# A change to a kernel

A Trainium2 kernel in Tile. Each change is traced through the code before it is run; then its result is given, and at the end why.

## The kernel

This version passes the check below. Parts that the changes do not touch are left out, as marked.

~~~python
from contextlib import ExitStack
import concourse.bass as bass
import concourse.tile as tile
from concourse import mybir
from concourse.masks import make_causal_mask, make_identity
from concourse._compat import with_exitstack
F32 = mybir.dt.float32
AF = mybir.ActivationFunctionType
ALU = mybir.AluOpType
AX = mybir.AxisListType
PSUM = bass.MemoryType.PSUM
P = 128
SIZES = (4,) * 8
NH = 16
DK = 16
MASKED = -1e30
LN_EPS = 1e-5
@with_exitstack
def decoder_layer(ctx: ExitStack, tc: tile.TileContext, a: dict, out: bass.AP):
    nc = tc.nc
    x, cx = a["x"], a["ctx_1024"]
    B, S, D = x.shape
    SK = cx.shape[1]
    NE, NS, _ = a["L0_ffn_slot_embeds"].shape
    HID = a["L0_ffn_w1"].shape[2]
    ND = D // P
    NHC = HID // P
    NG = len(SIZES)
    assert sum(SIZES) == B
    FIRST = [sum(SIZES[:g]) for g in range(NG)]
    WHERE = [(g, b) for g in range(NG) for b in range(SIZES[g])]
    GM = max(SIZES)
    NTM = GM * S
    HPC = P // DK
    HG = 4
    NQ = 4
    KC = [(k, min(P, SK - k)) for k in range(0, SK, P)]
    NKF = SK // P
    QUADS = [(c, r) for c in range(ND) for r in range(2)]
    NXP = 2
    QB, QN = 32, S // 4
    SQ = 4 * QB
    NKB = -(-SK // P)
    def pool(name, bufs, **kw):
        return ctx.enter_context(tc.tile_pool(name=name, bufs=bufs, **kw))
    const = pool("const", 1)
    stat = pool("stat", 4)
    dram = pool("dram", 3, space=bass.MemoryType.DRAM)
    ps_s = pool("ps_s", 1, space=PSUM)
    ps_m = pool("ps_m", 2, space=PSUM)
    ps_b = pool("ps_b", 2, space=PSUM)
    xpool = pool("xpool", 3)
    one = pool("one", 1)
    two = pool("two", 2)
    spool = pool("spool", 2)
    wpool = pool("expw", 1)
    ltp = pool("ltp", 1)
    ep = pool("ep", 2)
    wk = pool("wk", 2)
    COL, PIPE, HOP, LOAD = 0.00084, 0.25, 0.15, 1.28
    pe = {"t": 0.0, "slow": 1.25}
    waiting = {e: [] for e in ("DVE", "ACT", "POOL", "SP")}
    idle_from = {"DVE": 0.0, "ACT": 3.0, "POOL": 5.0, "SP": 0.0}
    tables = {"now": None, "gelus": 0}
    NEAR, FAR = 1.4, 0.4
    transfers = {"free": 0.0}
    class Mark:
        end = None
        def over(self):
            self.end = pe["t"]
    class Buf:
        def __init__(self, make=None, prev=None, before=(), ap=None, root=None, psum=False):
            self.make, self.prev, self.before, self.ap, self.root = make, prev, before, ap, root
            self.psum = psum
            self.writes, self.uses = [], []
        def get(self):
            if self.root is not None:
                return self.root.get()
            if self.ap is None:
                assert self.prev is None or self.prev.ap is not None
                self.ap = self.make()
            return self.ap
        def may(self):
            r = self.root or self
            return r.ap is not None or r.prev is None or r.prev.ap is not None
        def part(self):
            return Buf(root=self, before=self.before)
        def used(self, by):
            self.uses.append(by)
            if self.root is not None:
                self.root.uses.append(by)
        def written(self, by):
            self.writes.append(by)
            if self.root is not None:
                self.root.writes.append(by)
            self.used(by)
        def kept(self):
            m = Mark()
            self.used(m)
            return m
        def again(self):
            return Buf(ap=self.ap, before=self.uses)
    class Ring:
        def __init__(self, pool_, shape, name, bufs, psum=False):
            self.pool, self.shape, self.name, self.bufs = pool_, shape, name, bufs
            self.psum, self.past = psum, []
        def tile(self, name):
            return self.pool.tile(self.shape, F32, tag=self.name, name=name, bufs=self.bufs)
        def due(self, n=1):
            k = len(self.past) - self.bufs
            return [u for i in range(n) if 0 <= k + i < len(self.past) for u in self.past[k + i].uses]
        def new(self, name=None):
            k = len(self.past) - self.bufs
            b = Buf(
                make=lambda: self.tile(name or self.name), prev=self.past[-1] if self.past else None,
                before=self.past[k].uses if k >= 0 else (), psum=self.psum,
            )
            self.past.append(b)
            return b
    class Kept(Ring):
        def __init__(self, tiles, psum=False):
            Ring.__init__(self, None, None, None, len(tiles), psum)
            self.tiles, self.first = tiles, []
        def new(self, name=None):
            k = len(self.past)
            before = self.past[k - self.bufs].uses if k >= self.bufs else self.first
            self.past.append(Buf(ap=self.tiles[k % self.bufs], before=before, psum=self.psum))
            return self.past[-1]
    class Job:
        def __init__(self, dur, moves, emit, deps, writes, table, prio):
            self.dur, self.moves, self.emit, self.deps = dur, moves, emit, deps
            self.writes, self.table, self.prio = writes, table, prio
            self.end = self.ready = None
        def when(self):
            if self.ready is None:
                t = ends(self.deps + [u for b in self.writes for u in b.before])
                if t is None or not all(b.may() or b.prev in self.writes for b in self.writes):
                    return None
                self.ready = t + HOP
            return self.ready
    def ends(items):
        t = 0.0
        for i in items:
            e = i if isinstance(i, float) else i.end
            if e is None:
                return None
            t = max(t, e)
        return t
    def job(engine, dur, emit, reads=(), writes=(), table=None, prio=1, moves=0.0):
        deps = []
        for b in reads:
            if b.psum and not b.writes:
                b.written(pe["t"] + PIPE)
            deps += b.writes
        for b in writes:
            deps += b.uses
        j = Job(dur, moves, emit, deps, writes, table, prio)
        for b in reads:
            b.used(j)
        for b in writes:
            b.written(j)
        waiting[engine].append(j)
        return j
    def vec(dur, emit, reads, writes, **kw):
        return job("DVE", dur, emit, reads, writes, **kw)
    def act(dur, emit, reads, writes, **kw):
        return job("ACT", dur, emit, reads, writes, **kw)
    def gps(dur, emit, reads, writes, **kw):
        return job("POOL", dur, emit, reads, writes, **kw)
    def choice(engine):
        best = None
        for k, j in enumerate(waiting[engine]):
            w = j.when()
            if w is None or (j.table == "exp" and 0 < tables["gelus"] < NHC):
                continue
            s = max(idle_from[engine], w, 0.0)
            if engine == "SP" and j.prio > 1:
                s = max(s, transfers["free"] - NEAR)
            switch = LOAD if j.table and j.table != tables["now"] else 0.0
            key = (s + switch, j.prio, k)
            if best is None or key < best[0]:
                best = key, s, switch, j
        return best
    def run():
        while True:
# ... lines 186 to 191 left out
            waiting[e].remove(j)
            j.emit()
            if j.table:
                tables["now"] = j.table
# ... lines 196 to 198 left out
            j.end = s + switch + j.dur
            if j.moves:
                transfers["free"] = max(s + NEAR, transfers["free"]) + j.moves
                j.end = transfers["free"] + FAR
    def advance(*times):
        nxt = run()
        ahead = [t for t in (*times, nxt) if t is not None and t > pe["t"]]
        assert ahead, "nothing left that could go on"
        pe["t"] = min(ahead)
    def hold(items, fill=None):
        while True:
            run()
            t = ends(items)
            if t is not None and (t == 0.0 or t + HOP <= pe["t"]):
                return
            if fill is None or not fill():
                advance(None if t is None else t + HOP)
    def spend(cols, passes, share):
        pe["t"] += passes * (COL * cols / share + (0.012 if share > 1 else 0.0)) * pe["slow"]
    def size(ap):
        n = 1
        for d in ap.shape[1:]:
            n *= d
        return n
    def matmul(out, lhsT, rhs, share=1, **kw):
        nc.tensor.matmul(out, lhsT=lhsT, rhs=rhs, **kw)
        spend(max(size(rhs), size(lhsT) if share == 1 else 0), 2, share)
    def transpose(out, in_, identity):
        nc.tensor.transpose(out, in_, identity)
        spend(size(identity), 1, 1)
    class Banks(Ring):
        def __init__(self, pools, past=()):
            Ring.__init__(self, None, None, None, 2 * len(pools), psum=True)
            self.pools, self.past = pools, list(past)
        def tile(self, name):
            p, tag = self.pools[(len(self.past) - 1) % len(self.pools)]
            return p.tile([P, 512], F32, tag=tag, name=name)
    at = {}
    rings = {
        "small": Banks([(ps_m, "mm"), (ps_b, "big")]), "big": None,
        "pairs": Kept(
            [ps_s.tile([P, 2, 512], F32, tag=f"sc{i}", name=f"sc{i}") for i in range(2)], psum=True
        ),
    }
    def bank(name, ring="small", fill=None):
        hold(rings[ring].due(), fill)
        b = rings[ring].new(name)
        b.get()
        return b
    class Need:
        def __init__(self, *reads, banks=1, pairs=0, room=0, exps=None, when=None, t=0.0):
            self.reads, self.banks, self.pairs, self.room = reads, banks, pairs, room
            self.exps, self.when, self.t, self.seq = exps, when, t, 0
        def time(self):
            items = [w for b in self.reads for w in b.writes]
            if self.banks:
                items += rings["small"].due(self.banks)
            if self.pairs:
                items += rings["pairs"].due(self.pairs)
            if self.room:
                items += R["hT"].due(self.room)
            t = ends(items)
            return None if t is None else max(t + HOP, self.t)
    def free(when):
        return Need(banks=0, when=when)
    class Steps:
        def __init__(self, it, seq=None):
            self.it, self.need, self.result, self.seq = it, Need(banks=0), None, seq
        def blocked(self):
            return self.it is None or (self.need.when is not None and not self.need.when())
        def time(self):
            return None if self.blocked() else self.need.time()
        def fits(self):
            t = self.time()
            return t is not None and t <= pe["t"]
        def step(self):
            reads = self.need.reads
            try:
                self.need = next(self.it)
                self.need.seq = at.get(self.seq, 0)
            except StopIteration as end:
                self.it, self.result = None, end.value
            for b in reads:
                b.used(pe["t"])
    def drive(goal, *streams):
        while goal.it:
            run()
            ready = [s for s in streams if s.fits()]
            if ready:
                min(ready, key=lambda s: s.need.seq).step()
            else:
                advance(*(s.time() for s in streams))
        return goal.result
    ident = const.tile([P, P], F32, name="ident")
    make_identity(nc, ident)
    mhalf = const.tile([P, NE], F32, name="mhalf")
    nc.gpsimd.memset(mhalf, -0.5)
    NB1 = NE * NHC
    NROW = NB1 + 4 * ND
    gg = const.tile([P, ND], F32, name="gg")
    BQ, BK, NGM, SGM = NB1, NB1 + ND, NB1 + 2 * ND, NB1 + 3 * ND
    half = const.tile([P, 2], F32, name="half")
    qhalf = const.tile([P, 2], F32, name="qhalf")
    bvB = const.tile([P, D], F32, name="bvB")
    boB = const.tile([P, D], F32, name="boB")
    rope = const.tile([P, 2, 2, S], F32, name="rope")
    causal = const.tile([S, S], F32, name="causal")
    ones = const.tile([S, P], F32, name="ones")
    def fixed(shape, name):
        return Buf(ap=const.tile(shape, F32, name=name))
    cols = fixed([P, NROW], "cols")
    snT = fixed([P, ND, NE * NS], "snT")
    vpad = const.tile([P, len(KC), NH, 32], F32, name="vpad")
    vals = [Buf(ap=vpad[:, i]) for i in range(len(KC))]
    spad = fixed([S, NH, 32], "spad")
    wT = {}
    raws = {}
    def ring(pool_, shape, name, bufs):
        return Ring(pool_, shape, name, bufs)
    R = {
        "bnst": ring(stat, [S, 6], "bnst", 4), "bnmv": ring(stat, [S, 2], "bnmv", 4),
        "ve": ring(stat, [S, 1], "ve", 4), "rstd": ring(stat, [S, 1], "rstd", 4),
        "q": ring(stat, [S, 1], "q", 4), "r": ring(stat, [S, 1], "r", 4),
        "sm": ring(stat, [P, GM], "sm", 4), "ri": ring(stat, [P, GM], "ri", 4),
        "cnm": ring(stat, [S, GM], "cnm", 2), "cs": ring(stat, [S, GM], "cs", 2),
        "xnmax": ring(stat, [P, 2], "xnmax", 4),
        "x": ring(xpool, [S, GM, D], "x", 3),
        "p": Kept([const.tile([P, NH, P], F32, name="p")]), "ropeu": ring(one, [P, 4 * S], "ropeu", 1),
        "oT": ring(one, [P, ND, S], "oT", 1), "xoT": ring(one, [P, ND, S], "xoT", 1),
        "ctxT": ring(one, [P, ND, SK], "ctxT", 1), "xnT": ring(one, [P, ND, NTM], "xnT", 1),
        "nmB": ring(one, [P, NTM], "nmB", 2),
        "xh": ring(two, [S, D], "xh", 2), "xhT": ring(two, [P, ND, S], "xhT", 3),
        "wide": ring(two, [P, NH, DK], "wide", 2), "rb": ring(two, [P, ND * S], "rb", 2),
        "ropet": ring(two, [P, 4 * S], "ropet", 2), "rotk": ring(two, [P, ND, 2, S], "rotk", 2),
        "st": ring(two, [P, 4, HPC, QB], "st", 1),
        "sd": ring(dram, [P, 4 * HPC * QB], "sd", 3),
        "pT": ring(two, [P, 4, HPC, QB], "pT", 2), "ctx": ring(two, [P, len(KC), D], "ctx", 1),
        "kT": ring(two, [P, ND, SK], "kT", 2), "xqT": Kept(
            [const.tile([P, ND, 2, SQ], F32, name=f"xqT{i}") for i in range(2)]
        ),
        "xt": ring(two, [P, 4, NKB, HG, QB], "xt", 1),
        "xd": ring(dram, [P, 4 * NKB * HG * QB], "xd", 4),
        "xpT": ring(two, [P, 4, NKB, HG, QB], "xpT", NXP),
        "sums": ring(spool, [S, NH], "sums", 2), "nmax": ring(spool, [S, NH], "nmax", 2),
        "rinv": ring(spool, [S, NH], "rinv", 2), "xrinv": ring(spool, [P, HPC], "xrinv", 2),
        "xsums": ring(spool, [P, ND, NQ, 2], "xsums", 2),
        "lt": Kept(
            [ltp.tile([P, 2, NTM], F32, name=f"lt{i}") for i in range(NE // 2)]
        ),
        "xn": ring(ep, [S, GM, D], "xn", 2), "mx": ring(ep, [P, NE, GM], "mx", 2),
        "cinv": ring(ep, [S, GM], "cinv", 2),
        "w1": ring(wpool, [P, ND, HID], "w1", 1), "w2": ring(wpool, [P, NHC, D], "w2", 1),
        "b2": ring(wpool, [P, D], "b2", 2),
        "hT": ring(wk, [P, GM * NS], "hT", NHC), "diag": ring(wk, [S, GM, S], "diag", 1),
        "dT": Kept([const.tile([P, GM, P], F32, name=f"dT{i}") for i in range(2)]),
        "dt": ring(wk, [P, 4, GM, QB], "dt", 1), "dd": ring(dram, [P, 4 * GM * QB], "dd", 2),
        "cT": ring(wk, [P, NTM], "cT", 3),
        "disp": ring(wk, [P, 4, GM, QB], "disp", 2), "slT": ring(wk, [P, ND, GM * NS], "slT", 1),
        "eo": ring(wk, [P, 2, D], "eo", 2),
    }
    spare = const.tile([1, 1], F32, name="spare")
    def warm(table):
        if tables["now"] != table:
            f = AF.Exp if table == "exp" else AF.Gelu
            act(0.2, lambda: nc.scalar.activation(spare, mhalf[:1, :1], f), [], [], table=table, prio=2)
    def padded(t):
        return t.rearrange("k (m r) (u d) -> k m (r u) d", r=2, d=DK)[:, :, 0::3, :]
    def pairs(t):
        return t.rearrange("k (m r d) -> k m r d", r=2, d=DK)
    def load_raw(queue, nm, at):
        raw = R["hT"].new(f"raw{nm}")
        v = raw.get().rearrange("p (c d) -> p c d", c=ND)
        queue.dma_start(out=v, in_=a[f"L0_attn_{nm}"].rearrange("(c p) d -> p c d", p=P))
        raw.written(at)
        raws[nm] = raw
    def load_cross(nm, at):
        w = wT["x" + nm] = fixed([P, ND, D], f"xw{nm}")
        nc.sync.dma_start(out=w.ap, in_=a[f"L0_xattn_{nm}"].rearrange("(c p) o -> p c o", p=P))
        w.written(at)
    def turn_raw(nm):
        raw = raws.pop(nm)
        v = raw.get().rearrange("p (c d) -> p c d", c=ND)
        ps = bank(f"ps{nm}")
        pv = ps.get().rearrange("p (c o) -> p c o", c=ND)
        for oc in range(ND):
            for dc in range(ND):
                transpose(
                    pv[:, dc, oc * P : (oc + 1) * P], v[:, oc, dc * P : (dc + 1) * P], ident
                )
        wT[nm] = fixed([P, ND, D], f"wT{nm}")
        vec(0.69, lambda: nc.vector.tensor_copy(wT[nm].ap, pv), [ps], [wT[nm]], prio=0)
    def load_constants():
        load_raw(nc.scalar, "Wk", 5.0)
        load_raw(nc.scalar, "Wq", 6.5)
        nc.scalar.dma_start(out=rope, in_=a["rope"].rearrange("p (m f) n -> p m f n", f=2))
        load_raw(nc.sync, "Wv", 9.0)
        load_cross("Wk", 10.0)
        rows = R["hT"].new("rows")
        for r0, src in (
            (BQ, a["L0_xattn_bq"].rearrange("(c p) -> c p", p=P)),
            (BK, a["L0_xattn_bk"].rearrange("(c p) -> c p", p=P)),
            (0, a["L0_ffn_b1"].rearrange("e (c p) -> (e c) p", p=P)),
            (NGM, a["L0_ffn_norm_gamma"].rearrange("(c p) -> c p", p=P)),
            (SGM, a["L0_ffn_slot_norm_gamma"].rearrange("(c p) -> c p", p=P)),
        ):
            nc.sync.dma_start(out=rows.get()[r0 : r0 + src.shape[0], :P], in_=src)
        rows.written(13.0)
        load_raw(nc.sync, "Wo", 14.0)
        load_cross("Wv", 15.0)
        nc.sync.dma_start(out=bvB, in_=a["L0_xattn_bv"].partition_broadcast(P))
        nc.sync.dma_start(out=boB, in_=a["L0_xattn_bo"].partition_broadcast(P))
        load_cross("Wq", 17.5)
        load_cross("Wo", 18.5)
        se = R["w1"].new("se")
        return rows, se
    def load_slots(se):
        job(
            "SP", 0.4,
            lambda: nc.sync.dma_start(
                out=rows_of(se), in_=a["L0_ffn_slot_embeds"].rearrange("e s d -> s e d")
            ),
            [], [se], moves=4.8,
        ).deps.append(18.0)
    def make_constants():
        hmask = stat.tile([P, HPC], F32, name="hmask", bufs=1)
        nc.gpsimd.memset(hmask, 1.0)
        for base, cm, step in ((0, 1, -DK), (DK - 1, -1, DK)):
            nc.gpsimd.affine_select(
                out=hmask, in_=hmask, compare_op=ALU.is_ge, fill=0.0,
                base=base, pattern=[[step, HPC]], channel_multiplier=cm,
            )
        make_causal_mask(nc, causal, mask_val=MASKED)
        nc.gpsimd.memset(ones, 1.0)
        def halves():
            nc.vector.tensor_reduce(
                half, hmask.rearrange("p (g r) -> p r g", r=2), axis=AX.X, op=ALU.add
            )
            nc.vector.tensor_scalar(qhalf, half, float(DK) ** -0.5, None, ALU.mult)
        vec(0.4, halves, [], [], prio=3)
# ... lines 438 to 455 left out
    def turn_rows(rows):
        ps = bank("ps_cols")
        transpose(ps.get()[:, :NROW], rows.get()[:NROW, :P], ident[:NROW, :NROW])
        def take():
            nc.vector.tensor_copy(cols.ap, ps.get()[:, :NROW])
            nc.vector.tensor_tensor(
                gg, cols.ap[:, NGM : NGM + ND], cols.ap[:, SGM : SGM + ND], ALU.mult
            )
        vec(0.35, take, [ps], [cols], prio=0)
    def rows_of(se):
        return se.get().rearrange("p c (e d) -> p (c e) d", d=D)
    slots_kept = []
    def slots(se):
        n2 = Buf(ap=stat.tile([P, NE], F32, name="n2", bufs=1))
        rn = Buf(ap=stat.tile([P, NE], F32, name="rn", bufs=1))
        for e in range(NE):
            sq = R["eo"].new("sq")
            act(
                0.55,
                lambda e=e, sq=sq: nc.scalar.activation(
# ... lines 476 to 492 left out
        for dc in range(ND):
            for e0 in range(0, NE, 4):
                yield Need(*parts[e0 : e0 + 4], cols)
                ps = bank("ps_sn")
                for e in range(e0, e0 + 4):
                    transpose(
                        ps.get()[:, (e - e0) * NS : (e - e0 + 1) * NS],
                        rows_of(se)[:, e, dc * P : (dc + 1) * P],
                        ident,
                    )
                vec(
# ... lines 504 to 512 left out
    def load_x(g):
        if g < NG and g not in xs:
            t = xs[g] = R["x"].new("x")
            n, f = SIZES[g], FIRST[g]
            j = job(
                "SP", 0.4,
                lambda: nc.sync.dma_start(
                    out=t.get()[:, :n], in_=x[f : f + n].rearrange("b n d -> n b d")
                ),
                [], [t], moves=4.0,
            )
            for i in range(n):
# ... lines 525 to 527 left out
    def residual(b):
        g, i = WHERE[b]
        return xs[g].get()[:, i, :]
# ... lines 531 to 545 left out
    def transposed(xh, at, write, dst):
        ps = bank("ps_xhT")
        for dc in range(ND):
            transpose(
                ps.get()[:, dc * S : (dc + 1) * S], at()[:, dc * P : (dc + 1) * P], ident[:S, :S]
            )
        act(
            0.32,
            lambda: nc.scalar.copy(
                write(), ps.get()[:, : ND * S].rearrange("p (c n) -> p c n", c=ND)
            ),
# ... lines 557 to 574 left out
    def widened(rinv, heads, dur, n=S):
        wide = R["wide"].new()
        vec(
            dur,
            lambda: nc.vector.tensor_copy(
                wide.get()[:n, :heads], rinv.get().unsqueeze(2).to_broadcast([n, heads, DK])
            ),
            [rinv], [wide], prio=0,
        )
        return wide
    def spread(wide, heads, m=S):
        n = heads * DK // P
        w = wide.get()[:m, :heads].rearrange("n h d -> n (h d)")
        ps = bank("ps_rb")
        for c in range(n):
            transpose(ps.get()[:, c * m : (c + 1) * m], w[:, c * P : (c + 1) * P], ident[:m, :m])
        rb = R["rb"].new()
        act(
            0.15 + 0.09 * n,
            lambda: nc.scalar.copy(rb.get()[:, : n * m], ps.get()[:, : n * m]), [ps], [rb], prio=0,
        )
        return rb
    def project_out(b, oT, w):
        po = bank("ps_o")
        for dc in range(ND):
            matmul(
                po.get()[:S, :D], lhsT=oT.get()[:, dc, :], rhs=w.ap[:, dc, :],
                start=(dc == 0), stop=(dc == ND - 1),
            )
        vec(
            0.43,
            lambda: nc.vector.tensor_tensor(residual(b), po.get()[:S, :D], residual(b), ALU.add),
            [po, res[b]], [res[b]], prio=0,
        )
    SWAP = [i ^ 1 for i in range(32)]
    def rotation(xhT):
        ps = bank("ps_qk")
        for m, nm in enumerate(("Wq", "Wk")):
# ... lines 613 to 620 left out
        def by(v):
            return v.rearrange("p (m c n) -> p m c n", m=2, c=ND)
        def table(f):
            return rope[:, :, f, :].unsqueeze(2).to_broadcast([P, 2, ND, S])
# ... lines 625 to 638 left out
        def keys_():
            for r in range(2):
                nc.scalar.activation(
                    kT.get()[:, :, r, :], by(t.get())[:, 1], AF.Copy, scale=half[:, r : r + 1]
                )
        act(0.9, keys_, [t], [kT])
        return t, kT
    def self_v(xhT):
        pv = bank("ps_v")
        for dc in range(ND):
            matmul(
                pv.get()[:S, :D], lhsT=xhT.get()[:, dc, :], rhs=wT["Wv"].ap[:, dc, :],
                start=(dc == 0), stop=(dc == ND - 1),
            )
        new = state["spad"] = state["spad"].again()
        act(0.38, lambda: nc.scalar.copy(padded(spad.ap), pairs(pv.get()[:S, :D])), [pv], [new], prio=0)
    def squares(p, part, hs):
        st, sd, pT = R["st"].new(), R["sd"].new(), R["pT"].new()
        vec(
            2.03,
# ... lines 659 to 664 left out
        there_and_back(
            st, st.get, sd, pT, lambda: pT.get().rearrange("p g h u -> p g (h u)"), 1.3
        )
        return pT
    def there_and_back(t, source, d, to, target, moves):
        job(
            "SP", 0.35,
            lambda: nc.sync.dma_start(
                out=d.get(), in_=source().rearrange("p j h u -> p (j h u)")
            ),
            [t], [d], moves=moves,
        )
        job(
            "SP", 0.35,
            lambda: nc.sync.dma_start(
                out=target(), in_=d.get().rearrange("(g u) (j f) -> (u j) g f", u=QB, j=4)
            ),
            [d], [to], moves=1.1 * moves,
        )
    def self_scores(t, kT, early):
# ... lines 685 to 689 left out
        def issue(ts):
            for i in ts:
                sc[i] = rings["pairs"].new("sc")
            for c in range(ND):
                for i in ts:
                    for q in (2 * i, 2 * i + 1):
                        rows_ = slice(q * 32, (q + 1) * 32)
                        matmul(
                            sc[i].get()[:S, q % 2, c * 2 * S : (c + 1) * 2 * S],
                            lhsT=qT[rows_, c, :],
                            rhs=kT.get()[rows_, c, :, :],
                            share=2 * len(ts), start=True, stop=True,
                        )
        for i in range(2):
            for ts in pairs_:
                if ts[0] == i:
                    yield Need(t, kT, banks=0, pairs=len(ts), exps=(4.0, 8.0))
                    issue(ts)
            hs = slice(i * HPC, (i + 1) * HPC)
            part, s1, m1 = p.part(), sums.part(), nmax.part()
            parts.append(part)
# ... lines 711 to 727 left out
            gps(
                1.53,
                lambda hs=hs: nc.gpsimd.tensor_tensor(
                    p.get()[:S, hs, :S], p.get()[:S, hs, :S],
                    nmax.get()[:, hs].unsqueeze(2).to_broadcast([S, HPC, S]), ALU.subtract,
                ),
                [part, m1], [part],
            )
            act(
                0.87,
                lambda hs=hs: nc.scalar.activation(p.get()[:S, hs, :S], p.get()[:S, hs, :S], AF.Exp),
# ... lines 739 to 758 left out
    def self_turn(p, parts):
        pTs = []
        for q in range(NQ):
            yield Need(parts[q // 2], room=1)
            ps = bank("ps_pT")
            for i in range(HG):
                transpose(
                    ps.get()[:S, i * S : (i + 1) * S], p.get()[:S, q * HG + i, :S], ident[:S, :S]
                )
            pT = R["hT"].new("pT")
            act(
                0.49,
                lambda pT=pT, ps=ps: nc.scalar.copy(
                    pT.get()[:S, : HG * S], ps.get()[:S, : HG * S]
                ),
                [ps], [pT], prio=0,
            )
            pTs.append(pT)
        return pTs
    def self_values(pTs, rb, early):
        av = bank("ps_av")
        n = S if early else SQ
        for c in range(ND):
            for r in range(2):
                for q in range(NQ):
                    h = 2 * c + r
                    if early:
                        to = av.get()[q * 32 : (q + 1) * 32, c * n : (c + 1) * n]
                        pT = pTs[q].get()[:S, h * S : (h + 1) * S]
                    else:
                        to = av.get()[q * 32 : (q + 1) * 32, c * n : (c + 1) * n].rearrange(
                            "p (g u) -> p g u", u=QB
                        )
                        pT = pTs[q // 2].get()[:S, :, (q % 2) * HG + h, :]
                    matmul(
                        to, lhsT=spad.ap[:, c * HPC + 2 * q + r, :], rhs=pT,
                        share=NQ, start=(r == 0), stop=(r == 1),
                    )
# ... lines 797 to 807 left out
    def near(b, ahead):
        last = FIRST[state["group"] + 1] + SIZES[state["group"] + 1]
        return b < last + ahead
    def self_attention(rows):
        begun = {}
        def begin(b):
            yield free(lambda: near(b, 3) and b in res)
            if b == 0:
                for nm in ("Wk", "Wq"):
                    yield Need(raws[nm])
                    turn_raw(nm)
            xhT = yield from turned(b)
            yield Need(xhT, wT["Wq"], wT["Wk"])
            t, kT = rotation(xhT)
            begun[b] = xhT, t, kT
            if b == 0:
                yield Need(raws["Wv"])
                turn_raw("Wv")
                yield Need(rows)
                turn_rows(rows)
                state["columns"] = True
        yield from begin(0)
        for b in range(B):
            at["self_attention"] = b
            xhT, t, kT = begun.pop(b)
            yield Need(xhT, wT["Wv"])
            self_v(xhT)
            early = b < SIZES[0]
            p, parts, pTs, wide = yield from self_scores(t, kT, early)
            if b == 0:
                yield Need(raws["Wo"])
                turn_raw("Wo")
            if b + 1 < B and near(b + 1, 3):
                yield from begin(b + 1)
            if early:
                pTs = yield from self_turn(p, parts)
            marks = [pT.kept() for pT in pTs]
            yield Need(wide)
            rb = spread(wide, NH)
            yield Need(*pTs, state["spad"])
            oT = self_values(pTs, rb, early)
            for m in marks:
                m.over()
            yield Need(oT, wT["Wo"])
            project_out(b, oT, wT["Wo"])
            selfed.add(b)
            if b + 1 < B and b + 1 not in begun:
                yield from begin(b + 1)
    ctxs = {}
    def load_ctx(b):
        if b < B and b not in ctxs:
            t = ctxs[b] = R["ctx"].new()
            def emit():
                c_sb = t.get()
                nc.sync.dma_start(
                    out=c_sb[:, :NKF, :], in_=cx[b, : NKF * P].rearrange("(c p) d -> p c d", p=P)
                )
                if SK > NKF * P:
                    nc.sync.dma_start(out=c_sb[: SK - NKF * P, NKF, :], in_=cx[b, NKF * P :])
            job("SP", 0.8, emit, [], [t], moves=1.8)
    def context(b):
        load_ctx(b)
        ct = ctxs[b]
        cT, kT = R["ctxT"].new(), R["kT"].new()
        cparts = []
        for dc in range(ND):
            yield Need(ct)
            ps = bank("ps_cT")
            for i, (k0, n) in enumerate(KC):
                transpose(
                    ps.get()[:, k0 : k0 + n], ct.get()[:n, i, dc * P : (dc + 1) * P], ident[:n, :n]
                )
            act(
                0.46,
                lambda ps=ps, dc=dc: nc.scalar.copy(cT.get()[:, dc, :], ps.get()[:, :SK]),
                [ps], [cT], prio=0,
            )
        yield free(None)
        load_ctx(b + 1)
        for oc in range(ND):
            yield Need(cT, wT["xWk"], when=lambda: state["columns"])
            ps = bank("ps_kT")
            for dc in range(ND):
                matmul(
                    ps.get()[:, :SK], lhsT=wT["xWk"].ap[:, dc, oc * P : (oc + 1) * P],
                    rhs=cT.get()[:, dc, :],
                    start=(dc == 0), stop=(dc == ND - 1),
                )
            act(
                0.57,
                lambda ps=ps, oc=oc: nc.scalar.activation(
                    kT.get()[:, oc, :], ps.get()[:, :SK], AF.Identity,
                    bias=cols.ap[:, BK + oc : BK + oc + 1],
                ),
                [ps, cols], [kT], prio=0,
            )
        return cT, kT
    def context_values(cT):
        for i, (k0, n) in enumerate(KC):
            yield Need(cT, wT["xWv"])
            ps = bank("ps_xv")
            for dc in range(ND):
                matmul(
                    ps.get()[:n, :D], lhsT=cT.get()[:, dc, k0 : k0 + n], rhs=wT["xWv"].ap[:, dc, :],
                    start=(dc == 0), stop=(dc == ND - 1),
                )
            vals[i] = vals[i].again()
            vec(
                0.43,
                lambda ps=ps, i=i, n=n: nc.vector.tensor_tensor(
                    padded(vpad[:n, i]), pairs(ps.get()[:n, :D]), pairs(bvB[:n]), ALU.add
                ),
                [ps], [vals[i]], prio=0,
            )
    def quarters(t):
        return t.rearrange("p (g i) -> p g i", i=QB)[:, :, :QN]
    def cross_q(xhT):
        qT = R["xqT"].new()
        ps = bank("ps_xq")
        for oc in range(ND):
            for dc in range(ND):
                matmul(
                    ps.get()[:, oc * S : (oc + 1) * S],
                    lhsT=wT["xWq"].ap[:, dc, oc * P : (oc + 1) * P], rhs=xhT.get()[:, dc, :],
                    start=(dc == 0), stop=(dc == ND - 1),
                )
        def scale():
            for oc in range(ND):
                for r in range(2):
                    nc.vector.tensor_scalar(
                        quarters(qT.get()[:, oc, r, :]),
                        ps.get()[:, oc * S : (oc + 1) * S].rearrange("p (g i) -> p g i", i=QN),
                        cols.ap[:, BQ + oc : BQ + oc + 1], qhalf[:, r : r + 1], ALU.add, ALU.mult,
                    )
        vec(1.2, scale, [ps, cols], [qT], prio=0)
        return qT
    def cross_scores(kT, qT, sums, c, r, early):
        xpT = R["xpT"].new()
        p = []
        if not early:
            t_ = R["xt"].new()
        spots = [sums.part(), sums.part()]
        held = [None, None]
        def issue(ts):
            if early and ts[0] == 0:
                p.extend(R["hT"].new("p") for _ in range(NQ))
            for t in ts:
                held[t] = rings["pairs"].new("xsc")
            for t in ts:
                for q in (2 * t, 2 * t + 1):
                    rows_ = slice(q * 32, (q + 1) * 32)
                    matmul(
                        held[t].get()[:, q % 2, :SK], lhsT=qT.get()[rows_, c, r, :],
                        rhs=kT.get()[rows_, c, :], share=2 * len(ts), start=True, stop=True,
                    )
            warm("exp")
            for t in ts:
                nm, sc = R["xnmax"].new(), held[t]
                vec(
                    0.92,
                    lambda nm=nm, sc=sc: nc.vector.tensor_reduce(
                        nm.get(), sc.get()[:, :, :SK], axis=AX.X, op=ALU.max, negate=True
                    ),
                    [sc], [nm], prio=0,
                )
                def exps(t=t, nm=nm, sc=sc):
                    for i in range(2):
                        q = 2 * t + i
                        to = p[q].get() if early else sc.get()[:, i]
                        nc.scalar.activation(
                            to[:, :SK], sc.get()[:, i, :SK], AF.Exp,
                            bias=nm.get()[:, i : i + 1],
                            accum_out=sums.get()[:, c, q, r : r + 1],
                        )
                if early:
                    act(1.3, exps, [sc, nm], [*p[2 * t : 2 * t + 2], spots[t]], table="exp", prio=0)
                    continue
                e = sc.part()
                act(1.3, exps, [sc, nm], [e, spots[t]], table="exp", prio=0)
                def turn(t=t, sc=sc):
                    for i in range(2):
                        nc.vector.transpose(
                            t_.get()[:, :, :, 2 * t + i, :].rearrange("p j c u -> p c j u"),
                            sc.get()[:, i, : NKB * P].rearrange("p (c u j) -> p c j u", j=4, u=QB),
                        )
                vec(1.12, turn, [e], [t_], prio=0)
# ... lines 994 to 998 left out
        if state["group"] < 0:
            for t in range(2):
# ... lines 1001 to 1003 left out
                issue((t,))
        else:
            yield Need(kT, qT, banks=0, pairs=2, exps=(1.4, 4.6))
            issue((0, 1))
        return xpT, p, [h.kept() for h in (xpT, *p)]
    def cross_turn(xpT, p):
        for ci, (k0, n) in enumerate(KC):
            yield Need(*p)
            ps = bank("ps_xpT")
            for q in range(NQ):
                transpose(ps.get()[:n, q * SQ : (q + 1) * SQ], p[q].get()[:, k0 : k0 + n], ident)
            mine = xpT.part()
            f = nc.scalar.copy if ci == 1 else nc.vector.tensor_copy
            job(
                "ACT" if ci == 1 else "DVE", 0.49 if ci == 1 else 0.57,
                lambda f=f, ps=ps, n=n, ci=ci: f(
                    xpT.get()[:n, :, ci, :, :QN],
                    ps.get()[:n].rearrange("k (h g u) -> k g h u", h=NQ, u=QB)[:, :, :, :QN],
                ),
                [ps], [mine], prio=0,
            )
    def cross_values(c, halves, rb, xoT):
        av = bank("ps_xav")
        for r, xpT in enumerate(halves):
            for ci, (k0, n) in enumerate(KC):
                for q in range(NQ):
                    matmul(
                        av.get()[q * 32 : (q + 1) * 32, :S].rearrange("p (g i) -> p g i", i=QN),
                        lhsT=vpad[:n, ci, c * HPC + 2 * q + r, :],
                        rhs=xpT.get()[:n, :, ci, q, :QN],
                        share=NQ, start=(r == 0 and ci == 0), stop=(r == 1 and ci == len(KC) - 1),
                    )
        vec(
# ... lines 1037 to 1045 left out
    def cross_queries():
        for b in range(B):
            at["cross_queries"] = b
            yield free(lambda: near(b, 1) and b in selfed and b < 2 + len(queried))
            def bias(b=b):
                gps(
                    0.73,
                    lambda: nc.gpsimd.tensor_tensor(residual(b), residual(b), boB[:S], ALU.add),
                    [res[b]], [res[b]],
                )
            xhT = yield from turned(b, bias)
            yield Need(xhT, wT["xWq"], cols)
            queries[b] = cross_q(xhT)
    def cross_context():
        for b in range(B):
            at["cross_context"] = b
            yield free(lambda: near(b, 1))
            cT, keys[b] = yield from context(b)
            yield free(lambda: state["valued"] >= b - 1)
            yield from context_values(cT)
            given.add(b)
    def cross_softmax():
        for b in range(B):
            at["cross_softmax"] = b
            for i, (c, r) in enumerate(QUADS):
                n = b * len(QUADS) + i
                yield free(
                    lambda: b in queries and b in keys
                    and (state["flipped"] > n - 2 if b < SIZES[0] else state["turned"] > n - 4)
                )
                if i == 0:
                    summed[b] = R["xsums"].new()
                scored[n] = yield from cross_scores(keys[b], queries[b], summed[b], c, r, b < SIZES[0])
            queried.add(b)
    def cross_attention(b):
        xoT = R["xoT"].new()
        halves, held = [], []
        for i, (c, r) in enumerate(QUADS):
            n = b * len(QUADS) + i
            yield free(lambda: n in scored)
            xpT, p, marks = scored.pop(n)
# ... lines 1087 to 1094 left out
            if r == 1:
# ... lines 1096 to 1102 left out
                )
                wide = widened(rinv, HPC, 0.23, SQ)
                yield Need(wide)
                rb = spread(wide, HPC, SQ)
                yield free(lambda: b in given)
                yield Need(*halves, *vals)
# ... lines 1109 to 1113 left out
        state["valued"] = b
        yield Need(xoT, wT["xWo"])
        project_out(b, xoT, wT["xWo"])
        state["crossed"] = b
    def load_first(e):
        w1 = R["w1"].new()
        src = a["L0_ffn_w1"][e].rearrange("(c p) h -> p c h", p=P)
        for h in range(0, HID, HID // 4):
            hs = slice(h, h + HID // 4)
            job(
                "SP", 0.35,
                lambda hs=hs: nc.sync.dma_start(out=w1.get()[:, :, hs], in_=src[:, :, hs]),
                [], [w1.part()], prio=3, moves=1.1,
            )
        return w1
    def load_second(e):
        w2, b2 = R["w2"].new(), R["b2"].new()
        src = a["L0_ffn_w2"][e].rearrange("(c p) d -> p c d", p=P)
# ... lines 1132 to 1146 left out
        def __init__(self, g):
            self.nb, self.nt = SIZES[g], SIZES[g] * S
            self.xn, self.xnT, self.mx = R["xn"].new(), R["xnT"].new(), R["mx"].new()
            self.xns = [self.xn.part() for _ in range(self.nb)]
        def logits(self):
            self.disp = {}
            self.lt = [R["lt"].new() for _ in range(NE // 2)]
    def logit_squares(k, b, nm, cs):
        st, sd, l = R["st"].new(), R["sd"].new(), R["pT"].new()
        def turn():
            for i, lt in enumerate(k.lt):
                nc.vector.transpose(
                    st.get()[:, :, 2 * i : 2 * i + 2, :].rearrange("p j e u -> p e j u"),
                    lt.get()[:, :, b * S : b * S + P].rearrange(
                        "p e (u j) -> p e j u", j=4
                    ),
                )
        def flat():
            return l.get()[:S].rearrange("n g e u -> n (g e u)")
        vec(2.4, turn, k.lt, [st])
# ... lines 1167 to 1217 left out
    def crossing():
        for b in range(B):
            at["crossing"] = b
            g, i = WHERE[b]
            yield free(lambda: g <= state["group"] + 1)
            if i == 0:
                groups[g] = Group(g)
            yield from cross_attention(b)
            tokens(groups[g], i, b)
            turning.append((groups[g], i))
    def prepare(g):
        nb, nt = SIZES[g], SIZES[g] * S
        nm, cs, diag = R["cnm"].new(), R["cs"].new(), R["diag"].new()
# ... lines 1231 to 1310 left out
        ps = bank("ps_nm")
# ... lines 1312 to 1323 left out
        def lg():
            return lt.get()[:, e % 2, :nt]
# ... lines 1326 to 1385 left out
        cT = R["cT"].new()
        def lg():
            return lt.get()[:, e % 2, :nt]
# ... lines 1389 to 1398 left out
        for dc in range(ND):
# ... lines 1400 to 1417 left out
    late = []
    def run_expert(g, e, nxt, w, slT, cT, between, fill):
        w1, w2, b2 = w
        k = groups[g]
# ... lines 1422 to 1514 left out
    def flush(fill=None):
        while late:
            items, combine = late.pop(0)
            hold(items, fill)
            combine()
# ... lines 1520 to 1538 left out
    weights = (load_first(0), *load_second(0))
    def order():
        return (*streams[:2], steps, *streams[2:])
    drive(steps, *order(), state["slots"])
# ... lines 1543 to 1547 left out
    def routes(k, e):
        if e == 0:
            yield from soften(k, 0, True)
        if e + 1 < NE:
            yield from soften(k, e + 1)
        return (yield from route(k, e))
# ... lines 1554 to 1565 left out
        def clear(exps, layer):
            if exps is None:
                return True
            if layer:
                return left[True] * col + 1 <= exps[0]
            return left[False] * 2 * COL * D + 2 >= exps[1] - 2
        def able(layer):
            return [s for s in order() if s.it and clear(s.need.exps, layer)]
        def filler(layer):
            def fill():
                for s in able(layer):
                    if s.fits():
                        s.step()
                        return True
                return False
            return fill
# ... lines 1582 to 1613 left out
_INS = [
# ... lines 1615 to 1621 left out
_OUTS = [((32, 100, 256), "float32")]
def _rope_table(n):
    import numpy as np
    half = DK // 2
    freq = np.float32(10000.0) ** (-np.arange(half, dtype=np.float32) * np.float32(2.0) / np.float32(DK))
    ang = np.arange(n).astype(np.float32)[:, None] * freq[None, :]
    row = np.arange(P) % DK
    cos = np.cos(ang).T[row // 2]
    sin = np.sin(ang).T[row // 2] * np.where(row % 2 == 0, -1.0, 1.0)[:, None].astype(np.float32)
    scale = np.float32(DK**-0.5)
    return np.ascontiguousarray(np.stack([cos * scale, sin * scale, cos, sin], axis=1).astype(np.float32))
def kernel(**inputs):
# ... lines 1634 to 1642 left out
    for name, v in given.items():
        arrays[f"in_{name}_dram"] = v
        aps[name] = nc.dram_tensor(
            f"in_{name}_dram", v.shape, _mybir.dt.from_np(v.dtype), kind="ExternalInput"
        ).ap()
    outs = [
        nc.dram_tensor(f"out_{i}_dram", s, _mybir.dt.from_np(_np.dtype(t)), kind="ExternalOutput").ap()
# ... lines 1650 to 1657 left out
~~~

## The check

Each version is built for the chip and then run in the instruction-level simulator with its race detector on. The run must end, and the outputs must be finite and agree with the reference within bounds. A version can fail by a data race, a semaphore race, a deadlock, NaN or inf, wrong values, a read of memory that it has not written, or a refusal by the build. The simulator fills memory that was never written with NaN and refuses most reads of bytes that still belong to an earlier tile. Tile gives a tile its slot at its first write; tiles of one tag take their slots in the order in which the code first writes them, while other ready work may be reordered; a deadlock over slots is found when the kernel is built.

## Change 1, to the kernel above

~~~diff
--- before.py
+++ after.py
@@ -41,6 +41,7 @@
     QB, QN = 32, S // 4
     SQ = 4 * QB
     NKB = -(-SK // P)
+    NKC = -(-SK // 32)
     def pool(name, bufs, **kw):
         return ctx.enter_context(tc.tile_pool(name=name, bufs=bufs, **kw))
     const = pool("const", 1)
@@ -325,14 +326,14 @@
         "x": ring(xpool, [S, GM, D], "x", 3),
         "p": Kept([const.tile([P, NH, P], F32, name="p")]), "ropeu": ring(one, [P, 4 * S], "ropeu", 1),
         "oT": ring(one, [P, ND, S], "oT", 1), "xoT": ring(one, [P, ND, S], "xoT", 1),
-        "ctxT": ring(one, [P, ND, SK], "ctxT", 1), "xnT": ring(one, [P, ND, NTM], "xnT", 1),
+        "ctxT": ring(one, [P, (ND - 1) * SK + NKC * 32], "ctxT", 1), "xnT": ring(one, [P, ND, NTM], "xnT", 1),
         "nmB": ring(one, [P, NTM], "nmB", 2),
         "xh": ring(two, [S, D], "xh", 2), "xhT": ring(two, [P, ND, S], "xhT", 3),
         "wide": ring(two, [P, NH, DK], "wide", 2), "rb": ring(two, [P, ND * S], "rb", 2),
         "ropet": ring(two, [P, 4 * S], "ropet", 2), "rotk": ring(two, [P, ND, 2, S], "rotk", 2),
         "st": ring(two, [P, 4, HPC, QB], "st", 1),
         "sd": ring(dram, [P, 4 * HPC * QB], "sd", 3),
-        "pT": ring(two, [P, 4, HPC, QB], "pT", 2), "ctx": ring(two, [P, len(KC), D], "ctx", 1),
+        "pT": ring(two, [P, 4, HPC, QB], "pT", 2), "ctx": Kept([const.tile([P, len(KC), D], F32, name="ctx")]),
         "kT": ring(two, [P, ND, SK], "kT", 2), "xqT": Kept(
             [const.tile([P, ND, 2, SQ], F32, name=f"xqT{i}") for i in range(2)]
         ),
@@ -373,7 +374,8 @@
         raws[nm] = raw
     def load_cross(nm, at):
         w = wT["x" + nm] = fixed([P, ND, D], f"xw{nm}")
-        nc.sync.dma_start(out=w.ap, in_=a[f"L0_xattn_{nm}"].rearrange("(c p) o -> p c o", p=P))
+        order = "(p c) o -> p c o" if nm in ("Wk", "Wv") else "(c p) o -> p c o"
+        nc.sync.dma_start(out=w.ap, in_=a[f"L0_xattn_{nm}"].rearrange(order, p=P))
         w.written(at)
     def turn_raw(nm):
         raw = raws.pop(nm)
@@ -857,31 +859,60 @@
     def load_ctx(b):
         if b < B and b not in ctxs:
             t = ctxs[b] = R["ctx"].new()
-            def emit():
-                c_sb = t.get()
+            def rows_():
+                c_sb, k0 = t.get(), NKF * P
                 nc.sync.dma_start(
-                    out=c_sb[:, :NKF, :], in_=cx[b, : NKF * P].rearrange("(c p) d -> p c d", p=P)
-                )
-                if SK > NKF * P:
-                    nc.sync.dma_start(out=c_sb[: SK - NKF * P, NKF, :], in_=cx[b, NKF * P :])
-            job("SP", 0.8, emit, [], [t], moves=1.8)
+                    out=c_sb[:, :NKF, :], in_=cx[b, :k0].rearrange("(c p) d -> p c d", p=P)
+                )
+                if SK > k0:
+                    nc.sync.dma_start(out=c_sb[: SK - k0, NKF, :], in_=cx[b, k0:])
+            def blocks():
+                v = t.get().rearrange("p c d -> p (c d)").rearrange("p (m f) -> p m f", f=ND * 32)
+                flat = cx.rearrange("b k d -> (b k) d")[b * SK :]
+                whole = NKC if (b + 1) * SK + NKC * 32 - SK <= B * SK else SK // 32
+                for q in range(P // 32):
+                    fs = slice(q * ND * 32, (q + 1) * ND * 32)
+                    nc.sync.dma_start(
+                        out=v[q * 32 : (q + 1) * 32, :whole, :],
+                        in_=flat[: whole * 32, fs].rearrange("(m s) f -> s m f", s=32),
+                    )
+                    if whole < NKC:
+                        nc.sync.dma_start(
+                            out=v[q * 32 : q * 32 + SK - whole * 32, whole, :],
+                            in_=flat[whole * 32 : SK, fs],
+                        )
+            if b < SIZES[0]:
+                job("SP", 0.8, rows_, [], [t], moves=1.8)
+            else:
+                job("SP", 1.6, blocks, [], [t], moves=3.5)
+    def turned_ctx(cT, dc):
+        return cT.get()[:, dc * SK : (dc + 1) * SK]
     def context(b):
         load_ctx(b)
         ct = ctxs[b]
         cT, kT = R["ctxT"].new(), R["kT"].new()
-        cparts = []
         for dc in range(ND):
-            yield Need(ct)
-            ps = bank("ps_cT")
-            for i, (k0, n) in enumerate(KC):
-                transpose(
-                    ps.get()[:, k0 : k0 + n], ct.get()[:n, i, dc * P : (dc + 1) * P], ident[:n, :n]
-                )
-            act(
-                0.46,
-                lambda ps=ps, dc=dc: nc.scalar.copy(cT.get()[:, dc, :], ps.get()[:, :SK]),
-                [ps], [cT], prio=0,
-            )
+            if b < SIZES[0]:
+                yield Need(ct)
+                ps = bank("ps_cT")
+                for i, (k0, n) in enumerate(KC):
+                    transpose(ps.get()[:, k0 : k0 + n], ct.get()[:n, i, dc::ND], ident[:n, :n])
+                act(
+                    0.46,
+                    lambda ps=ps, dc=dc: nc.scalar.copy(turned_ctx(cT, dc), ps.get()[:, :SK]),
+                    [ps], [cT], prio=0,
+                )
+            else:
+                vec(
+                    0.8,
+                    lambda dc=dc: nc.vector.transpose(
+                        cT.get()[:, dc * SK : dc * SK + NKC * 32].rearrange("p (m s) -> p m s", s=32),
+                        ct.get().rearrange("p c d -> p (c d)").rearrange(
+                            "p (m r c) -> p c m r", c=ND, r=32
+                        )[:, dc],
+                    ),
+                    [ct], [cT],
+                )
         yield free(None)
         load_ctx(b + 1)
         for oc in range(ND):
@@ -890,7 +921,7 @@
             for dc in range(ND):
                 matmul(
                     ps.get()[:, :SK], lhsT=wT["xWk"].ap[:, dc, oc * P : (oc + 1) * P],
-                    rhs=cT.get()[:, dc, :],
+                    rhs=turned_ctx(cT, dc),
                     start=(dc == 0), stop=(dc == ND - 1),
                 )
             act(
@@ -908,7 +939,7 @@
             ps = bank("ps_xv")
             for dc in range(ND):
                 matmul(
-                    ps.get()[:n, :D], lhsT=cT.get()[:, dc, k0 : k0 + n], rhs=wT["xWv"].ap[:, dc, :],
+                    ps.get()[:n, :D], lhsT=turned_ctx(cT, dc)[:, k0 : k0 + n], rhs=wT["xWv"].ap[:, dc, :],
                     start=(dc == 0), stop=(dc == ND - 1),
                 )
             vals[i] = vals[i].again()
~~~

### Trace

1. The hunks in order.
- `NKC = -(-SK // 32)`: a new count of 32-key blocks.
- `"ctxT"` becomes flat, `[P, (ND - 1) * SK + NKC * 32]`, pool `one`, one slot.
- `"ctx"` leaves the ring in `two` and becomes a `Kept` tile `[P, len(KC), D]` in `const`.
- `load_cross`: `xWk` and `xWv` load in the order `(p c) o`.
- `load_ctx`: `rows_` (the old loads) for `b < 4`; `blocks`, new SP-queue DMAs into `ctx`, for `b >= 4`.
- `context`: the PE path reads `dc::ND` into bank `ps_cT`; the new path is `nc.vector.transpose` from `ctx` to `ctxT`.
- The `ps_kT` and `ps_xv` matmuls read `turned_ctx(cT, dc)`.

2. Sizes. `_OUTS` gives B = 32, S = 100, D = 256, so ND = 2. The value of SK is `cx.shape[1]`, which no printed line gives. The printed code bounds it: `ps.get()[:, :SK]` on a `[P, 512]` bank gives SK ≤ 512. `load_raw` views an `hT` tile as `[P, ND, D]` = 512 columns, so GM·NS = 512. The costs hint at the rest: `f = nc.scalar.copy if ci == 1` implies at least two chunks, and `sc.get()[:, i, : NKB * P]` fits 512, so NKB ≤ 4. The name `ctx_1024` cannot be SK. The cases that matter are fixed by SK mod 128, so the trace keeps SK open.

3. Feature order. Does the contraction still pair features? With `(p c) o -> p c o`, `xWk.ap[p, dc, :]` is weight row 2p + dc. On the early path `ct.get()[:n, i, dc::ND]` is `[n, 128]`, feature 2p + dc in column p, and the transpose puts it on partition p. Both matmuls contract `cT` chunk dc against `xWk` or `xWv` chunk dc, so the pairing holds. `xWq` and `xWo` keep `(c p)` and never meet `cT`. Output columns and biases are untouched. The strided operand is an element step along the free dimension, starting on an fp32 boundary.

4. Layout from `blocks`. `v` is `[P, M, 64]` with M = len(KC)·256/64 = 4·len(KC). For quadrant q, `v[q*32 + s, m, f] = flat[m*32 + s, q*64 + f]`. For q = 0 that is features 0–63, for q = 3 features 192–255. The input view `"p (m r c) -> p c m r"` at dc gives `in[q*32+s, m, r]` = key 32m + s, feature 64q + 2r + dc. The Trainium skill, VectorE: DVE Perf Modes, states that this transpose works on independent 32×32 blocks. So `out[q*32 + r, m, s]` holds feature 2(32q + r) + dc = 2p + dc of key 32m + s. This matches step 3.

5. Block counts of the new transpose. The output view has NKC blocks: `cT.get()[:, dc * SK : dc * SK + NKC * 32]`. The input view is not sliced on m and has 4·len(KC) blocks. Do they agree? They agree only if ceil(SK/32) = 4·ceil(SK/128), that is SK mod 128 is 0 or above 96. For SK = 500: NKC = 16, len(KC) = 4, equal. For SK = 400: NKC = 13 against 16, a shape mismatch that would be an illegal operand pair. The printed costs give evidence: `act(0.46, ...)` for a copy of SK columns against `0.49` for `HG * S` = 400 columns in `self_turn`, and 0.32 for 200 and 0.38 for 256 columns. The points 200 → 0.32 and 400 → 0.49 give 0.00085 per column plus 0.15; 0.46 gives SK near 365. Near 365–384, len(KC) = 3 and NKC = 12 = 4·3, so the counts agree for any SK from 353 to 384. Cross-check: `turn` costs 1.12 for 2·NKB·128 columns and `squares` 2.03 for 1024 columns at a different rate, which does not settle it; the reduce at 0.92 over 2·SK PSUM elements at 1.04 ns plus about 0.13 gives SK near 380. Both estimates land in the agreeing range; the step rests on an estimate, not on a printed value.

6. Are all bytes read by the transpose written? The padding `NKC * 32` and the branch `SK > k0` suggest SK is not a multiple of 32; take 353 ≤ SK < 384. For b = 4 to 30, `(b + 1) * SK + NKC * 32 - SK <= B * SK` holds, `whole = 12`, and all 12 blocks on all 128 partitions are written; the tail rows come from batch b + 1 and lie inside `cx`. For b = 31: 31·SK + 384 > 32·SK, so `whole = SK // 32 = 11` and block 11 gets only `SK - 352` partitions per quadrant. The other partitions of block 11 keep batch 30's data. The tile is `Kept`, one tile for the whole kernel, so those bytes were written under the same name and are finite. The first DVE read, b = 4, follows a full write, so the rows that `rows_` left unwritten never get read.

7. The spill in `ctxT`. The dc = 0 transpose writes columns 0–383, passing SK into chunk 1 by 384 − SK columns. The dc = 1 transpose writes SK to SK + 383, exactly the tile's end, (ND − 1)·SK + 384. Is dc = 1 emitted after dc = 0? In `job`, `deps += b.uses` for written buffers, and job 0 is in `cT.uses` when job 1 is made, so job 1 cannot be emitted before job 0 has an end. Tile tracks the overlapping writes in that order. The matmuls read `[dc*SK, (dc+1)*SK)` only, after `Need(cT, ...)` sees both writes ended. On the early path the copies fill exactly those ranges, and the pad is unread.

8. Reuse of `ctx` as a kept tile. Emission order now decides which batch is read. `Kept.new` sets `before = past[k - 1].uses`, the live list. On the DVE path both `vec` jobs are registered as uses of `ct` before `load_ctx(b + 1)`, so the next load's `when()` stays `None` until both transposes are emitted. On the early path each `Need(ct)` step marks a use at its end; the dc = 1 step ends at `yield free(None)`, before `load_ctx(b + 1)`. The dropped `yield Need(ct)` on the DVE path is replaced by `deps += b.writes` on `[ct]`. Semaphores for the four to eight DMAs come from Tile; their destinations are disjoint.

9. Slot of `ctxT`. One slot; its first write is now a DVE job held by `before`, the uses of the previous `cT`. `context(b)` runs after `context_values` of b − 1 has been emitted in the same generator, so every reader precedes the new write in program order and no slot cycle forms. The final use is marked before the next `R["ctxT"].new()` jobs can be chosen.

10. Legality and space. Both transpose operands are fp32 SBUF on 128 partitions with one input; `logit_squares` is no proof, but the 32×32 blocks and dim-0 partitions meet the stated rules. DMA destinations start at partitions 0, 32, 64, 96 through dim 0, with 256-byte runs. `ctxT` grows by under 128 bytes per partition and `ctx` keeps its size and single slot. The body of `run` is partly left out.

11. Weighing. No fault is certain. The largest risk is the unsliced m count in step 5, which would be a build refusal if SK fell outside the agreeing range. The riskiest new access is the b = 31 read of the partly refreshed last block, closed by `"ctx": Kept([const.tile(...)])` together with the full write at b = 30. The forecast is a pass.

Verdict before the run: it passes the check (chance of passing: 66 in 100).

### Result

The version passed the check.

## Why change 1 passed

A near version read memory that it had not written, or went out of bounds:

~~~text
RuntimeError: Attempt to read data for sbuf tensor ctx_17904 (id: 2900) accessed memory that's potentially conflicting with
  - ctx_17477 (line 109, id: 2830)
~~~

From that version to this one (the hunks that bear on the fault; 3 others are left out):

~~~diff
--- before.py
+++ after.py
@@ -334,5 +334,5 @@
         "st": ring(two, [P, 4, HPC, QB], "st", 1),
         "sd": ring(dram, [P, 4 * HPC * QB], "sd", 3),
-        "pT": ring(two, [P, 4, HPC, QB], "pT", 2), "ctx": ring(two, [P, len(KC), D], "ctx", 1),
+        "pT": ring(two, [P, 4, HPC, QB], "pT", 2), "ctx": Kept([const.tile([P, len(KC), D], F32, name="ctx")]),
         "kT": ring(two, [P, ND, SK], "kT", 2), "xqT": Kept(
             [const.tile([P, ND, 2, SQ], F32, name=f"xqT{i}") for i in range(2)]
@@ -890,14 +893,25 @@
         cT, kT = R["ctxT"].new(), R["kT"].new()
         for dc in range(ND):
-            vec(
-                0.8,
-                lambda dc=dc: nc.vector.transpose(
-                    cT.get()[:, dc * SK : dc * SK + NKC * 32].rearrange("p (m s) -> p m s", s=32),
-                    ct.get().rearrange("p c d -> p (c d)").rearrange(
-                        "p (m c r) -> p c m r", c=ND, r=32
-                    )[:, dc],
-                ),
-                [ct], [cT],
-            )
+            if b < SIZES[0]:
+                yield Need(ct)
+                ps = bank("ps_cT")
+                for i, (k0, n) in enumerate(KC):
+                    transpose(ps.get()[:, k0 : k0 + n], ct.get()[:n, i, dc::ND], ident[:n, :n])
+                act(
+                    0.46,
+                    lambda ps=ps, dc=dc: nc.scalar.copy(turned_ctx(cT, dc), ps.get()[:, :SK]),
+                    [ps], [cT], prio=0,
+                )
+            else:
+                vec(
+                    0.8,
+                    lambda dc=dc: nc.vector.transpose(
+                        cT.get()[:, dc * SK : dc * SK + NKC * 32].rearrange("p (m s) -> p m s", s=32),
+                        ct.get().rearrange("p c d -> p (c d)").rearrange(
+                            "p (m r c) -> p c m r", c=ND, r=32
+                        )[:, dc],
+                    ),
+                    [ct], [cT],
+                )
         yield free(None)
         load_ctx(b + 1)
~~~

The weak point is the last batch's `nc.vector.transpose`, which reads every block of `ct` on all 128 partitions. For b = 31 the test `(b + 1) * SK + NKC * 32 - SK <= B * SK` fails when SK is not a multiple of 32. Then `whole = SK // 32`, and the last block receives only `SK - whole * 32` rows per quadrant.

The deciding rule is the simulator's, seen in the message: most reads of bytes that still belong to an earlier tile are refused, this one among them. With `ring(two, [P, len(KC), D], "ctx", 1)` each batch gets a new tile in the same slot, so the unwritten rows belong to its predecessor. The message names two `ctx` tiles, `ctx_17904` and `ctx_17477`, likely batches 31 and 30; it does not name the reader, and the hunks shown do not include the near version's loads of `ctx`. `Kept([const.tile([P, len(KC), D], F32, name="ctx")])` makes one tile, and batch 30's full load wrote those rows under that name.

The original kernel had the ring too, but its transposes read only the loaded rows, `ct.get()[:n, i, ...]`.

The stale rows become columns past SK. Those of dc = 0 are overwritten by the dc = 1 transpose; those of dc = 1 land in the pad, which `turned_ctx` excludes. The ring version would therefore likely not corrupt outputs on a chip (not run).

The trace in hindsight. Step 6 decided it: it found the partly loaded last block at b = 31 and closed it with the `Kept` tile. Step 7 showed that the stale columns never reach a matmul. Steps 5 and 6 rested on a guess, since the value of SK is not printed: about 365 and 380 from the cost constants, which recompute. The successful build settles step 5's doubt that the output's NKC blocks match the input's 4·len(KC). The near version's message makes it likely that SK is not a multiple of 32, as step 6 assumed; its exact value stays unprinted. Steps 7 to 9 lean on `run`, which is partly left out.

To carry over. When a read is widened to whole 32×32 blocks, check the last trip, where the load may fill a block only in part: the remaining bytes must have been written under the same tile, not under an earlier tile of the slot. Then follow those surplus values to confirm that no consumer reads them.
